# A change to a kernel

A Trainium2 kernel in Tile for eight cores. Each change is traced through the code before it is run; then its result is given, and at the end why.

## The inputs

From the reference program:

~~~python
kernel_name = 'mk_early_fusion_d1_tok_img1024_r4_28f49a'
~~~

The reference program's inputs, by name, type and shape, before any split over the cores:

~~~text
x: bfloat16 [8, 1024, 256, 4]
txt: bfloat16 [8, 32, 256]
L0_tok_conv_w: bfloat16 [1024, 4]
L0_tok_conv_b: bfloat16 [1024]
L0_tok_read: bfloat16 [4]
L0_attn_Wq: bfloat16 [256, 256]
L0_attn_bq: bfloat16 [256]
L0_attn_Wk: bfloat16 [256, 256]
L0_attn_bk: bfloat16 [256]
L0_attn_Wv: bfloat16 [256, 256]
L0_attn_bv: bfloat16 [256]
L0_attn_Wo: bfloat16 [256, 256]
L0_attn_bo: bfloat16 [256]
L0_attn_m: bfloat16 [16]
L0_ffn_Wg: bfloat16 [8, 256]
L0_ffn_W1: bfloat16 [8, 256, 1024]
L0_ffn_b1: bfloat16 [8, 1024]
L0_ffn_W2: bfloat16 [8, 1024, 256]
L0_ffn_b2: bfloat16 [8, 256]
~~~

## The kernel

This version passes the check below. Parts that the changes do not touch are left out, as marked.

~~~python
import numpy as np
import ml_dtypes
import concourse.bass as bass
import concourse.tile as tile
from concourse import mybir
from concourse.libnrt import (
    TRN2_NUM_CORES_PER_NODE,
    PhysicalAddress,
    get_dma_mask_from_physical,
    logical_to_physical_core_id,
)
from concourse.kernels.custom_comms.operand import DstId, remote_transfer
BF = mybir.dt.bfloat16
F32 = mybir.dt.float32
F16 = mybir.dt.float16
U16 = mybir.dt.uint16
U32 = mybir.dt.uint32
I32 = mybir.dt.int32
A = mybir.AluOpType
# ... lines 20 to 26 stand in the diff
NODE = TRN2_NUM_CORES_PER_NODE
def input_shard_spec():
    b = ("core_a", "core_b", "hbm")
    return {"x": (b, None, None, None), "txt": (b, None, None)}
def rank0_sends(node_id_4):
    phys = [logical_to_physical_core_id(lg, node_id_4, trn_type="TRN2") for lg in range(NODE)]
    progs = {}
    for lg, ps in enumerate(phys):
        dst = phys[lg - lg % 8]
        progs[ps] = (lg % 8, dst, get_dma_mask_from_physical(ps, dst))
    return tuple(progs[p] for p in range(NODE))
def kernel(tc, ins, outs):
    nc = tc.nc
    V, S_, G, T = nc.vector, nc.scalar, nc.gpsimd, nc.tensor
    out = outs[0]
    ins = {k: v[tuple(slice(None) for _ in v.shape)] for k, v in ins.items()}
    p = np.arange(128)
    cbh = {}
    parts = []
    def add(name, a):
        cbh[name] = (sum(q.shape[1] for q in parts), a.shape[1])
# ... lines 48 to 72 stand in the diff
    inc_all = sum(bin(m).count("1") for r, d, m in rank0_sends(0)[:8] if r != 0)
    from contextlib import ExitStack
    with ExitStack() as st:
        cst = st.enter_context(tc.sbuf_pool(name="cst", bufs=1))
        wk = st.enter_context(tc.sbuf_pool(name="wk", bufs=2))
        pa = tc.sbuf_pool(name="pa", bufs=1)
        pa_ = pa.__enter__()
        xd = ins["x"].rearrange("b t d v -> (b t) (d v)").rearrange("(i p) c -> p i c", p=128)
        xall = pa_.tile([128, 8, 1024], BF, name="xall")
        zw = cst.tile([128, 512], BF, name="zw")
# ... lines 83 to 88 stand in the diff
        wo = cst.tile([128, 2, 256], BF, name="wo")
        brow = cst.tile([1, 1024], BF, name="brow")
        onesr = cst.tile([1, 512], BF, name="onesr")
        mrow = cst.tile([128, 16], BF, name="mrow")
        stg = pa_.tile([98, 128], BF, name="stg")
# ... lines 94 to 112 stand in the diff
        nc.sync.dma_start(stg[0:64, :], ins["L0_ffn_b1"].rearrange("e (m p) -> (e m) p", p=128))
        nc.sync.dma_start(stg[64:80, :], ins["L0_ffn_b2"].rearrange("e (m p) -> (e m) p", p=128))
        nc.sync.dma_start(stg[80:82, :], ins["L0_attn_bq"].rearrange("(m p) -> m p", p=128))
        nc.sync.dma_start(stg[82:98, :], ins["L0_ffn_Wg"].rearrange("e (m p) -> (e m) p", p=128))
        for e in range(NE):
            nc.sync.dma_start(w1[:, e], ins["L0_ffn_W1"][e].rearrange("(c p) h -> p c h", p=128))
            nc.sync.dma_start(w2[:, e], ins["L0_ffn_W2"][e].rearrange("(m p) d -> p m d", p=128))
        V.memset(onesr[:], 1.0)
        def cbs(n):
            o, w = cbl[n]
            return cb[:, o : o + w]
        def cfs(n):
            o, w = cfl[n]
            return cf[:, o : o + w]
        ident = cbs("ident")
        ones = cbs("ones")
        h = cst.tile([128, 9, 256], F32, name="h")
        h2 = h
# ... lines 131 to 162 stand in the diff
        V.tensor_scalar(mrd[:], cbs("mask32"), readp[:], None, op0=A.mult)
        hbp = pp.tile([128, 256], F32, tag="hp", name="hp", bufs=2)
        for k in range(8):
            T.matmul(hbp[:, k * 32 : k * 32 + 32], lhsT=cbT[:, k : k + 1].to_broadcast([128, 128]), rhs=mrd[:], start=True, stop=True)
        hb = pa_.tile([128, 256], F32, name="hb")
        V.tensor_copy(hb[:], hbp[:])
        cvals = cst.tile([128, 6], F32, name="cvals")
        for j, v in enumerate((float(np.e), 1056.0, -0.5, 1e-5, 1e-30)):
            V.memset(cvals[:, j : j + 1], v)
        ec, c1056, cmh, ceps, ctiny = (cvals[:, j : j + 1] for j in range(5))
        mm = cst.tile([128, 2, 8], F32, name="mm")
        V.tensor_tensor(mm[:], mrow[:].rearrange("p (a b) -> p a b", a=2), cfs("m8").unsqueeze(1).to_broadcast([128, 2, 8]), op=A.mult)
        sc = cst.tile([128, 2], F32, name="sc")
        V.tensor_reduce(sc[:], mm[:], axis=AX.X, op=A.add)
        V.tensor_scalar(sc[:], sc[:], -1.0, 80.0, op0=A.mult, op1=A.min)
        G.tensor_tensor(sc[:], ec.to_broadcast([128, 2]), sc[:], op=A.pow)
        V.tensor_scalar(sc[:], sc[:], 1.0, None, op0=A.add)
        V.reciprocal(sc[:], sc[:])
        V.tensor_scalar(sc[:], sc[:], -1.0, None, op0=A.mult)
# ... lines 182 to 188 stand in the diff
            V.bn_aggr(mv[0:P, :], bs[0:P, :])
            rs = wk.tile([128, 1], F32, name="rs", bufs=4)
            if act:
                S_.activation(rs[0:P, :], mv[0:P, 1:2], AF.Abs_reciprocal_sqrt, bias=ceps[0:P])
# ... lines 193 to 200 stand in the diff
            T.transpose(stp[:], stg[:], ident[0:98, 0:98])
            bT = cst.tile([128, 82], F32, name="bT")
            V.tensor_copy(bT[:], stp[:, 0:82])
            wgT = cst.tile([128, 8, 2], BF, name="wgT")
            V.tensor_copy(wgT[:].rearrange("p e c -> p (e c)"), stp[:, 82:98])
            return bT, wgT
        def tile_a(i):
            P = 128 if i < 8 else 32
            t0 = i * 128
            if i < 8:
                tp = pp.tile([128, 8, 128], BF, tag="tp", name="tp", bufs=2)
                for k in range(8):
                    T.transpose(tp[:, k, :], xall[:, i, k * 128 : k * 128 + 128], ident)
                S_.activation(xT[:, 0:4, 3 + t0 : 131 + t0], tp[:, 0:4, :], AF.Copy)
                V.tensor_copy(xT[:, 4:8, 3 + t0 : 131 + t0], tp[:, 4:8, :])
                yield
                hp = pp.tile([128, 256], F32, tag="hp", name="hp", bufs=2)
                for k in range(8):
                    for j in range(4):
                        T.matmul(hp[:, k * 32 : k * 32 + 32], lhsT=xT[:, k, t0 + j : t0 + j + 128], rhs=Sm[:, k * 4 + j, :], start=j == 0, stop=j == 3)
                V.tensor_tensor(h[:, i, :], hp[:], hb[:], op=A.add)
# ... lines 222 to 228 stand in the diff
                T.transpose(tp[:, c, 0:P], hn[0:P, c * 128 : c * 128 + 128], ident[0:P, 0:P])
            S_.activation(hnT[:, :, t0 : t0 + P], tp[:, :, 0:P], AF.Copy)
            yield
            kv = pp.tile([128, 512], F32, tag="kv", name="kv", bufs=2)
            T.matmul(kv[0:P, :], lhsT=ones[0:1, 0:P], rhs=brow[:, 0:512], start=True, stop=False)
            for c in range(2):
                T.matmul(kv[0:P, :], lhsT=hnT[:, c, t0 : t0 + P], rhs=wqkv[:, c, 0:512], start=False, stop=c == 1)
            sq = pa_.tile([128, 256], BF, name="sq", bufs=2)
            S_.activation(sq[0:P, :], kv[0:P, 0:256], AF.Square)
            ssq = wk.tile([128, 16], F32, name="ssq")
            V.tensor_reduce(ssq[0:P, :], sq[0:P, :].rearrange("p (a b) -> p a b", b=16), axis=AX.X, op=A.add)
            inv = wk.tile([128, 16], F32, name="inv")
            V.tensor_scalar(ssq[0:P, :], ssq[0:P, :], 1e-24, None, op0=A.max)
            S_.activation(inv[0:P, :], ssq[0:P, :], AF.Abs_reciprocal_sqrt)
            vv = pa_.tile([128, 256], BF, name="vv", bufs=2)
            S_.activation(vv[0:P, :], kv[0:P, 256:512], AF.Copy)
            yield
            kh = pa_.tile([128, 256], BF, name="kh", bufs=2)
            V.tensor_tensor(
                kh[0:P, :].rearrange("p (a b) -> p a b", b=16),
                kv[0:P, 0:256].rearrange("p (a b) -> p a b", b=16),
                inv[0:P, :].unsqueeze(2).to_broadcast([P, 16, 16]),
                op=A.mult,
            )
            yield
            for c in range(2):
                T.matmul(kvacc[:, c, :], lhsT=vv[0:P, c * 128 : c * 128 + 128], rhs=kh[0:P, c * 128 : c * 128 + 128],
                         start=False, stop=i == 7 and c == 1, skip_group_check=True)
        def q_block(t0, N):
            for f in range(2):
                qp = pp.tile([128, 512], F32, tag="tp", name="qp", bufs=2)
                T.matmul(qp[:, 0:N], lhsT=brow[:, 768 + f * 128 : 896 + f * 128], rhs=onesr[:, 0:N], start=True, stop=False)
# ... lines 261 to 271 left out
        def prep_gen():
# ... lines 273 to 275 left out
            prep["bT"], prep["wgT"] = late_prep()
# ... lines 277 to 279 left out
        starts.append((2, tile_a(8)))
        starts.append((9, q_block(0, 512)))
        starts.append((11, q_block(512, 512)))
        starts.append((12, q_block(1024, 32)))
        starts.append((5, prep_gen()))
        starts.sort(key=lambda t: t[0])
        live, tick = [], 0
        while starts or live:
            while starts and starts[0][0] <= tick:
                live.append(starts.pop(0)[1])
            for gen in list(live):
                try:
                    next(gen)
                except StopIteration:
                    live.remove(gen)
            tick += 1
        bT, wgT = prep["bT"], prep["wgT"]
        b1T, b2T = bT[:, 0:64], bT[:, 64:80]
        kvm = pa_.tile([128, 2, 128], BF, name="kvm")
        for c in range(2):
            V.scalar_tensor_tensor(kvm[:, c, :], kvacc[:, c, :], sc[:, c : c + 1], cbs("blk16"), op0=A.mult, op1=A.mult)
        M = cst.tile([128, 2, 256], BF, name="M")
        for c in range(2):
            mp = pp.tile([128, 256], F32, tag="hp", name="hp", bufs=2)
            T.matmul(mp[:], lhsT=kvm[:, c, :], rhs=wo[:, c, :], start=True, stop=True)
            V.tensor_copy(M[:, c, :], mp[:])
        psA.__exit__(None, None, None)
        pa.__exit__(None, None, None)
        pd = st.enter_context(tc.sbuf_pool(name="pd", bufs=1, reuse_waits="tile"))
# ... lines 309 to 418 stand in the diff
            V.scalar_tensor_tensor(th[:], th[:], 1.0, dn[:], op0=A.add, op1=A.mult)
            z = pt([128, nt], F32, "z")
            V.tensor_reduce(z[:], th[:, :, 0:8], axis=AX.X, op=A.add)
# ... lines 422 to 438 stand in the diff
                nt = d["nt"]
                tots.append((d["pos"][:, nt, :], d["pos"][:, 2 * nt + 1, :]))
            (a0, a), (b0, b) = tots
            cnt = cst.tile([128, 2, 8], F32, name="cnt")
            g1 = cst.tile([128, 8], F32, name="g1c1")
            V.tensor_tensor(g1[:], a, a0, op=A.subtract)
            g2 = cst.tile([128, 8], F32, name="g2c1")
            V.tensor_tensor(g2[:], b, b0, op=A.subtract)
            V.tensor_tensor(cnt[:, 0, :], a0, b0, op=A.add)
# ... lines 448 to 457 stand in the diff
            cm = cst.tile([128, 8, 2, 8], F32, name="cm")
            V.tensor_tensor(cm[:].rearrange("p r c e -> p r (c e)"), ca[:].rearrange("p r c e -> p r (c e)"), ltm[:].unsqueeze(2).to_broadcast([128, 8, 16]), op=A.mult)
            base = cst.tile([128, 2, 8], F32, name="base")
            V.tensor_reduce(base[:].rearrange("p c e -> p (c e)"), cm[:].rearrange("p r c e -> p (c e) r"), axis=AX.X, op=A.add)
# ... lines 462 to 467 stand in the diff
                V.tensor_tensor(adj[:, 1, :], base[:, 1, :], (a0, b0)[k], op=A.subtract)
                if k == 0:
                    V.tensor_copy(adj[:, 0, :], base[:, 0, :])
                else:
                    V.tensor_tensor(adj[:, 0, :], base[:, 0, :], a0, op=A.add)
                    V.tensor_tensor(adj[:, 1, :], adj[:, 1, :], g1[:], op=A.add)
                sl = cst.tile([128, 2, nt, 8], F32, name=f"sl{k}")
# ... lines 475 to 541 stand in the diff
                        T.transpose(tp[0:P, k, c, :], ygb[:, b * 128 : b * 128 + P, c], ident)
# ... lines 543 to 552 stand in the diff
                rank, dst, mask = rank0_sends(arm.node_id_4 & 1)[arm.pa.phys]
                if rank == 0:
                    cc.wait_inc(sem, inc_all, acquire=[recv[:, :, t0:t1, :]])
                else:
                    pa2 = PhysicalAddress.from_phys(dst)
                    cc.remote_dma_fused([
# ... lines 559 to 581 stand in the diff
~~~

## The check

Each version is built for the chip and then run in the instruction-level simulator with its race detector on. The run must end, and the outputs must be finite and agree with the reference within bounds. A version can fail by a data race, a semaphore race, a deadlock, NaN or inf, wrong values, a read of memory that it has not written, or a refusal by the build. The simulator fills memory that was never written with NaN and refuses most reads of bytes that still belong to an earlier tile. Tile gives a tile its slot at its first write; tiles of one tag take their slots in the order in which the code first writes them, while other ready work may be reordered; a deadlock over slots is found when the kernel is built. The race detector takes semaphore waits and drains, with what follows from them, as order. Queue order serves between TensorE's matmuls and transposes, except in the row-tile case below; on another engine it does not order a compute instruction's write after an earlier compute instruction's read, whatever the distance. It also counts as data races, when nothing orders them, two engines on one PSUM bank and 32-partition quadrant, reads included; two matmuls from different row tiles of one tiling mode into one bank and quadrant; and two Pool instructions in which different Q7 cores both read or both write the same 16 partitions, the cores being counted from each operand's start partition. A wait on an engine's compute instruction covers its earlier compute instructions. Most reads of SBUF or PSUM bytes last written under another tensor's name are refused, padding included.

## Change 1, to the kernel above

~~~diff
--- before.py
+++ after.py
@@ -20,7 +20,9 @@
 AF = mybir.ActivationFunctionType
 AX = mybir.AxisListType
 ET = mybir.EngineType
-CAP = 336
+CAP = 320
+CAPS = 336
+YN = 1104 + CAPS
 CAPG = 2218.0
 NE = 8
 GROUPS = [list(range(0, 4)), list(range(4, 9))]
@@ -48,25 +50,27 @@
         parts.append(np.asarray(a, np.float32))
     add("ident", np.eye(128))
     add("mask32", (p[:, None] // 4 == np.arange(32)[None]))
+    add("m4", (p[:, None] % 4 == np.arange(4)[None]))
+    na0 = sum(q.shape[1] for q in parts)
     add("blk16", (p[:, None] // 16 == p[None] // 16))
     add("tri", (p[:, None] < p[None]))
     add("ones", np.ones((128, 128)))
-    add("zero", np.zeros((128, 256)))
+    add("ecaps", np.tile(CAPS * np.arange(8.0), (128, 1)))
     cb_np = np.concatenate(parts, 1).astype(ml_dtypes.bfloat16)
     cbl = dict(cbh)
     cbh.clear()
     parts.clear()
-    add("iota16a", np.tile(16.0 * np.arange(NE * CAP // 16), (128, 1)))
     add("iota16", np.tile(np.arange(16.0), (128, 1)))
     add("iota8", np.tile(np.arange(8.0), (128, 1)))
     add("rsel", (p[:, None] % 16 == p[None] % 16))
     add("m8", (p[:, None] // 16 == np.arange(8)[None]))
-    add("m4", (p[:, None] % 4 == np.arange(4)[None]))
     add("tokid", p[:, None] + 128.0 * np.arange(5)[None])
     add("lt8", np.tile((np.arange(8)[None] < np.arange(8)[:, None]).reshape(1, 64), (128, 1)))
     add("ones1", np.ones((128, 128)))
     cf_np = np.concatenate(parts, 1).astype(np.float32)
     cfl = dict(cbh)
+    ch_np = np.tile(16.0 * np.arange(NE * CAPS // 16), (128, 1)).astype(np.float16)
+    ch_d = nc.inline_tensor(ch_np, name="ch")
     cb_d = nc.inline_tensor(cb_np, name="cb")
     cf_d = nc.inline_tensor(cf_np, name="cf")
     same = rank0_sends(0) == rank0_sends(1)
@@ -83,6 +87,7 @@
         V.memset(zw[:], 0.0)
         cb = cst.tile([128, cb_np.shape[1]], BF, name="cb")
         cvs = pa_.tile([8, 640], BF, name="cvs")
+        iota16a = cst.tile([128, NE * CAPS // 16], F16, name="iota16a")
         rd = pa_.tile([128, 4], BF, name="rd")
         cf = cst.tile([128, cf_np.shape[1]], F32, name="cf")
         wqkv = pa_.tile([128, 2, 768], BF, name="wqkv")
@@ -94,19 +99,22 @@
         txt = pa_.tile([32, 256], BF, name="txt")
         w1 = cst.tile([128, NE, 2, 1024], BF, name="w1")
         w2 = cst.tile([128, NE, 8, 256], BF, name="w2")
-        S_.dma_start(cb[:], cb_d[:])
-        nc.sync.dma_start(xall[:, 0, :], xd[:, 0, :])
         S_.dma_start(cvs[:, 0:512], ins["L0_tok_conv_w"].rearrange("(k p) j -> k (p j)", k=8))
-        nc.sync.dma_start(xall[:, 1, :], xd[:, 1, :])
+        S_.dma_start(cb[:, 0:na0], cb_d[:, 0:na0])
         G.dma_start(rd[:], ins["L0_tok_read"].partition_broadcast(128))
-        G.dma_start(cf[:], cf_d[:])
-        G.dma_start(cvs[:, 512:640], ins["L0_tok_conv_b"].rearrange("(k p) -> k p", k=8))
+        for i in (0, 1):
+            nc.sync.dma_start(xall[:, i, :], xd[:, i, :])
+        S_.dma_start(cvs[:, 512:640], ins["L0_tok_conv_b"].rearrange("(k p) -> k p", k=8))
         G.dma_start(txt[:], ins["txt"].rearrange("b t d -> (b t) d"))
         G.dma_start(mrow[:], ins["L0_attn_m"].partition_broadcast(128))
-        for i in (2, 4, 6):
-            nc.sync.dma_start(xall[:, i : i + 2, :], xd[:, i : i + 2, :])
+        G.dma_start(cb[:, na0:], cb_d[:, na0:])
+        G.dma_start(cf[:], cf_d[:])
+        G.dma_start(iota16a[:], ch_d[:])
+        nc.sync.dma_start(xall[:, 2:4, :], xd[:, 2:4, :])
         for j, n in enumerate(("L0_attn_Wk", "L0_attn_Wv", "L0_attn_Wq")):
             nc.sync.dma_start(wqkv[:, :, j * 256 : (j + 1) * 256], ins[n].rearrange("(c p) f -> p c f", p=128))
+        for i in (4, 6):
+            nc.sync.dma_start(xall[:, i : i + 2, :], xd[:, i : i + 2, :])
         for j, n in enumerate(("L0_attn_bk", "L0_attn_bv", "L0_attn_bo", "L0_attn_bq")):
             nc.sync.dma_start(brow[:, j * 256 : (j + 1) * 256], ins[n].unsqueeze(0))
         nc.sync.dma_start(wo[:], ins["L0_attn_Wo"].rearrange("(c p) f -> p c f", p=128))
@@ -131,32 +139,36 @@
         hnT = pa_.tile([128, 2, 1056], BF, name="hnT")
         qhT = cst.tile([128, 2, 1056], BF, name="qhT")
         recv = cst.tile([128, 7, 9, 256], BF, name="recv")
-        G.memset(recv[:].rearrange("p a b c -> p (a b c)").bitcast(U32), 0)
         xT = pa_.tile([128, 8, 1028], BF, name="xT")
         V.memset(xT[:, :, 0:4], 0.0)
         psA = tc.psum_pool(name="psA", bufs=1)
         pp = psA.__enter__()
         st.enter_context(tc.manual_schedule())
-        kvacc = pp.tile([128, 2, 128], F32, name="kvacc")
-        for _ in range(24):
-            T.matmul(kvacc[:].rearrange("p a b -> p (a b)"), lhsT=zw[:, 0:128], rhs=zw[:, 0:256], start=True, stop=True)
+        kvb = pp.tile([128, 512], F32, name="kvb")
+        kvacc = kvb[:, 0:256].rearrange("p (a b) -> p a b", a=2)
+        def warm(n, N=512):
+            for _ in range(n):
+                T.matmul(kvb[:, 0:N], lhsT=zw[:, 0:128], rhs=zw[:, 0:N], start=True, stop=True)
+        warm(10)
         cvp = pp.tile([128, 5, 8], BF, tag="misc", name="misc", bufs=1)
         for j in range(5):
             src = cvs[:, 0:512].rearrange("k (p j) -> k p j", j=4)[:, :, j] if j < 4 else cvs[:, 512:640]
             T.transpose(cvp[:, j, :], src, ident[0:8, 0:8])
         rp = cst.tile([128, 4], F32, name="rp")
-        V.tensor_tensor(rp[:], rd[:], cfs("m4"), op=A.mult)
+        V.tensor_tensor(rp[:], rd[:], cbs("m4"), op=A.mult)
         readp = cst.tile([128, 1], F32, name="readp")
         V.tensor_reduce(readp[:], rp[:], axis=AX.X, op=A.add)
         cwr = pa_.tile([128, 8, 4], F32, name="cwr")
         V.tensor_scalar(cwr[:], cvp[:, 0:4, :].rearrange("p j k -> p k j"), readp[:], None, op0=A.mult)
         Sm = pa_.tile([128, 32, 32], BF, name="Sm")
-        V.tensor_tensor(
-            Sm[:],
-            cbs("mask32").unsqueeze(1).to_broadcast([128, 32, 32]),
-            cwr[:].rearrange("p k j -> p (k j)").unsqueeze(2).to_broadcast([128, 32, 32]),
-            op=A.mult,
-        )
+        for q, eng in ((0, V), (1, G)):
+            eng.tensor_tensor(
+                Sm[:, q * 16 : q * 16 + 16, :],
+                cbs("mask32").unsqueeze(1).to_broadcast([128, 16, 32]),
+                cwr[:, q * 4 : q * 4 + 4, :].rearrange("p k j -> p (k j)").unsqueeze(2).to_broadcast([128, 16, 32]),
+                op=A.mult,
+            )
+        warm(12)
         cbT = cst.tile([128, 8], BF, name="cbT")
         V.tensor_copy(cbT[:], cvp[:, 4, :])
         mrd = pa_.tile([128, 32], BF, name="mrd")
@@ -182,7 +194,7 @@
         G.tensor_tensor(sc[:], c1056.to_broadcast([128, 2]), sc[:], op=A.pow)
         rep16 = cst.tile([16, 128], F16, name="rep16")
         V.tensor_copy(rep16[:], cfs("rsel")[0:16, :])
-        def layernorm(src, dst, P, act):
+        def layernorm(src, dst, P, act, eng):
             bs = wk.tile([128, 6], F32, name="bs", bufs=4)
             V.bn_stats(bs[0:P, :], src)
             mv = wk.tile([128, 2], F32, name="mv", bufs=4)
@@ -193,8 +205,15 @@
             else:
                 V.tensor_scalar(rs[0:P, :], mv[0:P, 1:2], 1e-5, None, op0=A.add)
                 G.tensor_tensor(rs[0:P, :], rs[0:P, :], cmh[0:P], op=A.pow)
-            V.tensor_scalar(dst, src, mv[0:P, 0:1], rs[0:P, :], op0=A.subtract, op1=A.mult)
-        T.matmul(kvacc[:].rearrange("p a b -> p (a b)"), lhsT=cbs("zero")[0:1, 0:128], rhs=cbs("zero")[0:1, 0:256], start=True, stop=False, skip_group_check=True)
+            if eng is S_:
+                nm = wk.tile([128, 1], F32, name="nm", bufs=4)
+                V.scalar_tensor_tensor(nm[0:P, :], mv[0:P, 0:1], -1.0, rs[0:P, :], op0=A.mult, op1=A.mult)
+                S_.activation(dst, src, AF.Identity, bias=nm[0:P, :], scale=rs[0:P, :])
+            else:
+                eng.tensor_scalar(dst, src, mv[0:P, 0:1], rs[0:P, :], op0=A.subtract, op1=A.mult)
+        G.memset(recv[:].rearrange("p a b c -> p (a b c)").bitcast(U32), 0)
+        dact = cst.tile([128, 1], F32, name="dact")
+        T.matmul(kvb[:, 0:256], lhsT=zw[0:1, 0:128], rhs=zw[0:1, 0:256], start=True, stop=False, skip_group_check=True)
         G.tensor_copy(h[0:32, 8, :], txt[:])
         def late_prep():
             stp = pp.tile([128, 98], BF, tag="misc", name="misc", bufs=1)
@@ -222,7 +241,7 @@
             else:
                 G.tensor_copy(h[0:32, 8, :], txt[:])
             hn = wk.tile([128, 256], BF, name="hn")
-            layernorm(h[0:P, i, :], hn[0:P, :], P, True)
+            layernorm(h[0:P, i, :], hn[0:P, :], P, True, G if i < 6 else V)
             yield
             tp = pp.tile([128, 2, 128], BF, tag="misc", name="misc", bufs=1)
             for c in range(2):
@@ -309,110 +328,144 @@
         ps = st.enter_context(tc.psum_pool(name="psB", bufs=1, reuse_waits="tile"))
         cnt_all = cst.tile([1, 8, 16], F32, name="cnt_all")
         cc = st.enter_context(tc.collective(replica_groups=[list(range(8))], shared_outs=[recv[:], cnt_all[:]], sems=3))
-        def phase_b(g):
+        ys = []
+        yps = []
+        for k in range(2):
+            y = pd.tile([128, YN], U32, name=f"y{k}")
+            G.memset(y[:], 0)
+            ys.append(y)
+            yp = ps.tile([128, 512], F32, name=f"yp{k}")
+            T.matmul(yp[:], lhsT=zw[0:1, 0:128], rhs=zw[0:1, 0:512], start=True, stop=True)
+            yps.append(yp)
+        def misc(shape, dt):
+            return ps.tile(shape, dt, tag="misc", name="misc", bufs=2)
+        def group(g):
             tiles = GROUPS[g]
             nt = len(tiles)
             ntok = sum(128 if i < 8 else 32 for i in tiles)
-            hn2T = pd.tile([128, 576], U32, name="hn2T", bufs=2)
-            hb16 = hn2T[:].bitcast(BF).rearrange("p (t c) -> p t c", c=2)
-            lg = pd.tile([128, nt, 8], F32, name=f"lg{g}")
-            mx = pd.tile([128, nt, 8], F32, name=f"mx{g}")
-            ix = pd.tile([128, nt, 8], U32, name=f"ix{g}")
+            d = dict(g=g, tiles=tiles, nt=nt, ntok=ntok, nb=2 * nt)
+            hn2T = pd.tile([128, 576], U32, tag="hn2T", name="hn2T", bufs=2)
+            mk = lambda n, shape, dt: d.__setitem__(n, pd.tile(shape, dt, name=f"{n}{g}"))
+            d["hn2T"] = hn2T
+            mk("lg", [128, nt, 8], F32)
+            mk("mx", [128, nt, 8], F32)
+            mk("ix", [128, nt, 8], U32)
+            mk("oh", [128, 2, nt + 1, 8], BF)
+            mk("idx", [128, NE * CAPS // 16 + 2], U16)
+            mk("cidx", [128, 2 * nt * 8 + 8], U16)
+            G.memset(d["oh"][:, :, nt, :], 0.0)
+            G.memset(d["idx"][:, NE * CAPS // 16 :], 0)
+            G.memset(d["cidx"][:, 2 * nt * 8 :], 0)
             if 8 in tiles:
-                V.memset(lg[:, nt - 1, :], 0.0)
-                V.memset(mx[:, nt - 1, :], 0.0)
-                V.memset(ix[:, nt - 1, :], 1000)
-            for ti, i in enumerate(tiles):
-                P = 128 if i < 8 else 32
-                t0 = i * 128
-                ap = ps.tile([128, 256], F32, name="misc", bufs=2)
-                T.matmul(ap[0:P, :], lhsT=ones[0:1, 0:P], rhs=brow[:, 512:768], start=True, stop=False)
-                for c in range(2):
-                    T.matmul(ap[0:P, :], lhsT=qhT[:, c, t0 : t0 + P], rhs=M[:, c, :], start=False, stop=c == 1)
-                V.tensor_tensor(h2[0:P, i, :], ap[0:P, :], h[0:P, i, :], op=A.add)
-                hn = wk.tile([128, 256], BF, name="hn")
-                layernorm(h2[0:P, i, :], hn[0:P, :], P, g == 0)
-                tp = ps.tile([128, 2, 128], BF, name="misc", bufs=2)
-                for c in range(2):
-                    T.transpose(tp[:, c, 0:P], hn[0:P, c * 128 : c * 128 + 128], ident[0:P, 0:P])
-                S_.activation(hb16[:, ti * 128 : ti * 128 + P, :], tp[:, :, 0:P].rearrange("p c t -> p t c"), AF.Copy)
-                lp = ps.tile([128, 8], F32, name="misc", bufs=2)
-                for c in range(2):
-                    T.matmul(lp[0:P, :], lhsT=hb16[:, ti * 128 : ti * 128 + P, c], rhs=wgT[:, :, c], start=c == 0, stop=c == 1)
-                V.tensor_copy(lg[0:P, ti, :], lp[0:P, :])
-                V.max(mx[0:P, ti, :], lg[0:P, ti, :])
-                V.max_index(ix[0:P, ti, :], mx[0:P, ti, :], lg[0:P, ti, :])
-            return dict(g=g, nt=nt, ntok=ntok, hn2T=hn2T, lg=lg, mx=mx, ix=ix, tiles=tiles)
+                G.memset(d["lg"][:, nt - 1, :], 0.0)
+                G.memset(d["mx"][:, nt - 1, :], 0.0)
+                G.memset(d["ix"][:, nt - 1, :], 1000)
+            return d
+        def tile_b(d, ti):
+            i = d["tiles"][ti]
+            hb16 = d["hn2T"][:].bitcast(BF).rearrange("p (t c) -> p t c", c=2)
+            lg, mx, ix = d["lg"], d["mx"], d["ix"]
+            P = 128 if i < 8 else 32
+            t0 = i * 128
+            ap = misc([128, 256], F32)
+            T.matmul(ap[0:P, :], lhsT=ones[0:1, 0:P], rhs=brow[:, 512:768], start=True, stop=False)
+            for c in range(2):
+                T.matmul(ap[0:P, :], lhsT=qhT[:, c, t0 : t0 + P], rhs=M[:, c, :], start=False, stop=c == 1)
+            V.tensor_tensor(h2[0:P, i, :], ap[0:P, :], h[0:P, i, :], op=A.add)
+            hn = wk.tile([128, 256], BF, name="hn")
+            layernorm(h2[0:P, i, :], hn[0:P, :], P, True, S_ if ti % 2 else V)
+            yield
+            tp = misc([128, 2, 128], BF)
+            for c in range(2):
+                T.transpose(tp[:, c, 0:P], hn[0:P, c * 128 : c * 128 + 128], ident[0:P, 0:P])
+            S_.activation(hb16[:, ti * 128 : ti * 128 + P, :], tp[:, :, 0:P].rearrange("p c t -> p t c"), AF.Copy)
+            yield
+            lp = misc([128, 8], F32)
+            for c in range(2):
+                T.matmul(lp[0:P, :], lhsT=hb16[:, ti * 128 : ti * 128 + P, c], rhs=wgT[:, :, c], start=c == 0, stop=c == 1)
+            V.tensor_copy(lg[0:P, ti, :], lp[0:P, :])
+            V.max(mx[0:P, ti, :], lg[0:P, ti, :])
+            V.max_index(ix[0:P, ti, :], mx[0:P, ti, :], lg[0:P, ti, :])
         def phase_c(d):
-            g, nt = d["g"], d["nt"]
-            nb = 2 * nt
-            lg, mx = d["lg"], d["mx"]
+            g, nt, nb = d["g"], d["nt"], d["nb"]
+            n2 = nb + 2
+            lg, mx, oh = d["lg"], d["mx"], d["oh"]
             pt = lambda shape, dt, n: pd.tile(shape, dt, name=f"{n}{g}")
+            bc4 = lambda ap, k: ap.unsqueeze(1).unsqueeze(1).to_broadcast([128, 2, nt, k])
             ei = pt([128, 2, nt], F32, "ei")
             V.tensor_copy(ei[:], d["ix"][:, :, 0:2].rearrange("p i c -> p c i"))
-            oh = pt([128, 2, nt + 1, 8], BF, "oh")
-            V.memset(oh[:, :, nt, :], 0.0)
-            V.tensor_tensor(oh[:, :, 0:nt, :], cfs("iota8").unsqueeze(1).unsqueeze(1).to_broadcast([128, 2, nt, 8]),
-                            ei[:].unsqueeze(3).to_broadcast([128, 2, nt, 8]), op=A.is_equal)
+            V.tensor_tensor(oh[:, :, 0:nt, :], bc4(cfs("iota8"), 8), ei[:].unsqueeze(3).to_broadcast([128, 2, nt, 8]), op=A.is_equal)
+            yield
             ohf = oh[:].rearrange("p c i e -> p (c i) e")
-            n2 = nb + 2
-            pp_ = ps.tile([128, n2, 8], F32, name="misc", bufs=2)
-            T.matmul(pp_[:].rearrange("p b e -> p (b e)"), lhsT=cbs("tri"), rhs=ohf.rearrange("p b e -> p (b e)"), start=True, stop=False, skip_group_check=True)
+            pq = misc([128, n2, 8], F32)
+            T.matmul(pq[:].rearrange("p b e -> p (b e)"), lhsT=cbs("tri"), rhs=ohf.rearrange("p b e -> p (b e)"), start=True, stop=False, skip_group_check=True)
             real = [b for b in range(n2) if b % (nt + 1) != nt]
             for b in real:
-                w = n2 - 1 - b
-                T.matmul(pp_[:, b + 1 :, :], lhsT=ones, rhs=ohf[:, b, :].unsqueeze(1).to_broadcast([128, w, 8]),
-                         start=False, stop=b == real[-1], skip_group_check=True)
-            pos = pt([128, n2, 8], F32, "pos")
-            V.tensor_copy(pos[:], pp_[:])
-            ne = pt([128, 8], I32, "ne")
-            V.tensor_scalar(ne[:], pos[:, n2 - 1, :], 1.0, float(CAP), op0=A.max, op1=A.min)
+                T.matmul(pq[:, b + 1 :, :], lhsT=ones, rhs=ohf[:, b, :].unsqueeze(1).to_broadcast([128, n2 - 1 - b, 8]), start=False, stop=False, skip_group_check=True)
+            for c in range(2):
+                T.matmul(pq[:, c * (nt + 1) : c * (nt + 1) + nt, :], lhsT=ones[0:1, :], rhs=cbs("ecaps")[0:1, :].unsqueeze(1).to_broadcast([1, nt, 8]),
+                         start=False, stop=c == 1, skip_group_check=True)
+            ecap = pt([128, 2, nt], F32, "ecap")
+            V.tensor_scalar(ecap[:], ei[:], float(CAPS), float(CAP), op0=A.mult, op1=A.add)
+            yield
             sel = pt([128, n2, 8], F32, "sel")
-            V.tensor_tensor(sel[:], pos[:], ohf, op=A.mult)
-            psel = pt([128, n2], F32, "psel")
-            V.tensor_reduce(psel[:], sel[:], axis=AX.X, op=A.add)
-            p2 = psel[:].rearrange("p (c i) -> p c i", c=2)[:, :, 0:nt]
-            ov = pt([128, 2, nt], F32, "ov")
-            V.tensor_scalar(ov[:], p2, float(CAP), 1e6, op0=A.is_ge, op1=A.mult)
-            slot = pt([128, 2, nt], F32, "slot")
-            V.scalar_tensor_tensor(slot[:], ei[:], float(CAP), p2, op0=A.mult, op1=A.add)
-            V.tensor_tensor(slot[:], slot[:], ov[:], op=A.add)
+            V.tensor_tensor(sel[:], pq[:], ohf, op=A.mult)
+            psel = pt([128, 2, nt + 1], F32, "psel")
+            V.tensor_reduce(psel[:].rearrange("p c i -> p (c i)"), sel[:], axis=AX.X, op=A.add)
+            sraw = psel[:, :, 0:nt]
             sli = pt([128, 2, nt], I32, "sli")
-            V.tensor_copy(sli[:], slot[:])
+            V.tensor_tensor(sli[:], sraw, ecap[:], op=A.min)
             lo = pt([128, 2, nt], I32, "lo")
             V.tensor_scalar(lo[:], sli[:], 15, None, op0=A.bitwise_and)
             hi = pt([128, 2, nt], F32, "hi")
-            V.tensor_tensor(hi[:], slot[:], lo[:], op=A.subtract)
-            na = NE * CAP // 16
+            V.tensor_tensor(hi[:], sli[:], lo[:], op=A.subtract)
             ohb = pt([128, 2, nt, 16], F16, "ohb")
-            V.tensor_tensor(ohb[:], cfs("iota16").unsqueeze(1).unsqueeze(1).to_broadcast([128, 2, nt, 16]),
-                            lo[:].unsqueeze(3).to_broadcast([128, 2, nt, 16]), op=A.is_equal)
+            V.tensor_tensor(ohb[:], bc4(cfs("iota16"), 16), lo[:].unsqueeze(3).to_broadcast([128, 2, nt, 16]), op=A.is_equal)
             V.tensor_tensor(ohb[:], ohb[:], cfs("tokid")[:, 0:nt].unsqueeze(1).unsqueeze(3).to_broadcast([128, 2, nt, 16]), op=A.mult)
-            ip = ps.tile([16, na], F32, name="misc", bufs=2)
+            na = NE * CAPS // 16
+            ohas = []
             for b in range(nb):
-                c, i = b // nt, b % nt
-                oha = wk.tile([128, na], F16, name="oha")
-                V.tensor_scalar(oha[:], cfs("iota16a"), hi[:, c, i : i + 1], None, op0=A.is_equal)
-                T.matmul(ip[:], lhsT=ohb[:, c, i, :], rhs=oha[:], start=b == 0, stop=b == nb - 1)
+                oha = pd.tile([128, na], F16, tag="oha", name="oha", bufs=10)
+                (G if b % 4 == 3 else V).tensor_scalar(oha[:], iota16a[:], hi[:, b // nt, b % nt : b % nt + 1], None, op0=A.is_equal)
+                ohas.append(oha)
+            pos = pt([128, n2, 8], F32, "pos")
+            V.tensor_copy(pos[:], pq[:])
+            ne = pt([128, 8], I32, "ne")
+            V.tensor_scalar(ne[:], pos[:, n2 - 1, :], 1.0, float(CAP), op0=A.max, op1=A.min)
+            yield
+            ip = misc([16, na], F32)
+            for b in range(nb):
+                T.matmul(ip[:], lhsT=ohb[:, b // nt, b % nt, :], rhs=ohas[b][:], start=b == 0, stop=b == nb - 1)
             i16 = pt([16, na], F16, "i16")
-            V.tensor_copy(i16[:], ip[:])
-            ip2 = ps.tile([128, na], F32, name="misc", bufs=2)
+            S_.activation(i16[:], ip[:], AF.Copy)
+            yield
+            ip2 = misc([128, na], F32)
             T.matmul(ip2[:], lhsT=rep16[:], rhs=i16[:], start=True, stop=True)
-            idx = pt([128, na + 2], U16, "idx")
-            V.memset(idx[:, na:], 0)
-            V.tensor_copy(idx[:, 0:na], ip2[:])
-            xs = pd.tile([128, NE * CAP], U32, name="xs", bufs=2)
+            idx = d["idx"]
+            V.tensor_scalar(idx[:, 0:na], ip2[:], float(d["ntok"] - 1), None, op0=A.min)
+            xs = pd.tile([128, NE * CAPS], U32, tag="xs", name="xs", bufs=2)
             for k in range(4):
-                a0 = k * 2 * CAP // 16
-                G.indirect_copy(xs[:, k * 2 * CAP : (k + 1) * 2 * CAP], d["hn2T"][:, 0 : d["ntok"]], idx[:, a0 : a0 + 2 * CAP // 16 + 1], True)
-            m1, m2 = mx[:, :, 0], mx[:, :, 1]
-            df = pt([128, nt, 8], F32, "df")
-            V.tensor_tensor(df[:], lg[:], mx[:, :, 0:1].to_broadcast([128, nt, 8]), op=A.subtract)
-            e2 = pt([128, nt, 10], F32, "e2")
-            V.tensor_copy(e2[:, :, 0:8], df[:])
+                a0 = k * 2 * CAPS // 16
+                G.indirect_copy(xs[:, k * 2 * CAPS : (k + 1) * 2 * CAPS], d["hn2T"][:, 0 : d["ntok"]], idx[:, a0 : a0 + 2 * CAPS // 16 + 1], True)
+            d.update(xs=xs, pos=pos, ne=ne)
+            yield
+            olt = pt([128, 2, nt, 8], BF, "olt")
+            V.tensor_tensor(olt[:], ei[:].unsqueeze(3).to_broadcast([128, 2, nt, 8]), bc4(cfs("iota8"), 8), op=A.is_lt)
+            yield
+            of = misc([128, 8], F32)
+            for b in range(nb):
+                T.matmul(of[:], lhsT=ones, rhs=olt[:, b // nt, b % nt, :], start=b == 0, stop=b == nb - 1)
+            off = pt([128, 8], I32, "off")
+            V.tensor_copy(off[:], of[:])
+            d["off"] = off
+            offd = pt([128, 8], F32, "offd")
+            V.tensor_tensor(offd[:], of[:], cbs("ecaps"), op=A.subtract)
+            yield
+            e2 = pt([128, nt, 9], F32, "e2")
+            V.tensor_tensor(e2[:, :, 0:8], lg[:], mx[:, :, 0:1].to_broadcast([128, nt, 8]), op=A.subtract)
             V.tensor_tensor(e2[:, :, 8], mx[:, :, 1], mx[:, :, 0], op=A.subtract)
             th = pt([128, nt, 9], F32, "th")
-            S_.activation(th[:], e2[:, :, 0:9], AF.Tanh, scale=0.5)
+            S_.activation(th[:], e2[:], AF.Tanh, scale=0.5)
             dn = pt([128, nt, 9], F32, "dn")
             V.tensor_scalar(dn[:], th[:], -1.0, 1.0, op0=A.mult, op1=A.add)
             V.reciprocal(dn[:], dn[:])
@@ -422,17 +475,25 @@
             gt = pt([128, 2, nt], F32, "gt")
             V.reciprocal(gt[:, 0, :], z[:])
             V.tensor_tensor(gt[:, 1, :], gt[:, 0, :], th[:, :, 8], op=A.mult)
-            cl = pt([128, 2, nt], F32, "cl")
-            V.tensor_scalar(cl[:], slot[:], float(NE * CAP - 1), None, op0=A.min)
-            rs_ = pt([128, nb, 8], F32, "rsx")
-            V.tensor_tensor(rs_[:], cfs("m8").unsqueeze(1).to_broadcast([128, nb, 8]),
-                            cl[:].rearrange("p c i -> p (c i)").unsqueeze(2).to_broadcast([128, nb, 8]), op=A.mult)
-            cp = ps.tile([128, nb * 8], F32, name="misc", bufs=2)
-            T.matmul(cp[:], lhsT=cfs("rsel"), rhs=rs_[:].rearrange("p b a -> p (b a)"), start=True, stop=True)
-            cidx = pt([128, nb * 8 + 8], U16, "cidx")
-            V.memset(cidx[:, nb * 8 :], 0)
-            V.tensor_copy(cidx[:, 0 : nb * 8], cp[:])
-            d.update(oh=oh, pos=pos, ne=ne, psel=psel, p2=p2, gt=gt, xs=xs, cidx=cidx, ov=ov, nb=nb)
+            yield
+            p2 = pt([128, 2, nt], F32, "p2")
+            V.scalar_tensor_tensor(p2[:], ei[:], -float(CAPS), sraw, op0=A.mult, op1=A.add)
+            ov = pt([128, 2, nt], F32, "ov")
+            V.tensor_scalar(ov[:], p2[:], float(CAP), 1e6, op0=A.is_ge, op1=A.mult)
+            osel = pt([128, 2, nt, 8], F32, "osel")
+            V.tensor_tensor(osel[:], oh[:, :, 0:nt, :], bc4(offd[:], 8), op=A.mult)
+            cs = pt([128, 2, nt], F32, "cs")
+            V.tensor_reduce(cs[:], osel[:], axis=AX.X, op=A.add)
+            V.tensor_tensor(cs[:], cs[:], sraw, op=A.add)
+            yield
+            rsx = pt([128, nb, 8], F32, "rsx")
+            V.tensor_tensor(rsx[:], cfs("m8").unsqueeze(1).to_broadcast([128, nb, 8]),
+                            cs[:].rearrange("p c i -> p (c i)").unsqueeze(2).to_broadcast([128, nb, 8]), op=A.mult)
+            yield
+            cp = misc([128, nb * 8], F32)
+            T.matmul(cp[:], lhsT=cfs("rsel"), rhs=rsx[:].rearrange("p b a -> p (b a)"), start=True, stop=True)
+            V.tensor_scalar(d["cidx"][:, 0 : nb * 8], cp[:], 1103.0, None, op0=A.min)
+            d.update(p2=p2, gt=gt, ov=ov)
         def drops(ds):
             tots = []
             for d in ds:
@@ -448,10 +509,13 @@
             V.tensor_tensor(cnt[:, 1, :], g1[:], g2[:], op=A.add)
             inc = cc.remote_dma_broadcast_einops(cnt_all[:], cnt[0:1].rearrange("p c e -> p (c e)"), remote_sem=cc.sems[0], repeat="R p f -> S p R f")
             cc.wait_inc(cc.sems[0], inc, acquire=[cnt_all[:]])
-            cps = ps.tile([128, 128], F32, name="misc", bufs=2)
+            for _ in range(14):
+                yield
+            cps = misc([128, 128], F32)
             T.matmul(cps[:], lhsT=cfs("ones1")[0:1, :], rhs=cnt_all[:].rearrange("p r f -> p (r f)"), start=True, stop=True)
             ca = cst.tile([128, 8, 2, 8], F32, name="ca")
             V.tensor_copy(ca[:].rearrange("p r c e -> p (r c e)"), cps[:])
+            yield
             pid = V.partition_id()
             ltm = cst.tile([128, 8], F32, name="ltm")
             V.tensor_copy(ltm[:], cfs("lt8")[:, bass.ds(pid * 8, 8)])
@@ -462,6 +526,7 @@
             t0 = cst.tile([128, 8], F32, name="tall0")
             V.tensor_reduce(t0[:], ca[:, :, 0, :].rearrange("p r e -> p e r"), axis=AX.X, op=A.add)
             V.tensor_tensor(base[:, 1, :], base[:, 1, :], t0[:], op=A.add)
+            yield
             for k, d in enumerate(ds):
                 nt = d["nt"]
                 adj = cst.tile([128, 2, 8], F32, name=f"adj{k}")
@@ -475,67 +540,66 @@
                 V.tensor_tensor(sl[:], d["oh"][:, :, 0:nt, :], adj[:].unsqueeze(2).to_broadcast([128, 2, nt, 8]), op=A.mult)
                 rk = cst.tile([128, 2, nt], F32, name=f"rk{k}")
                 V.tensor_reduce(rk[:], sl[:], axis=AX.X, op=A.add)
-                V.tensor_tensor(rk[:], rk[:], d["p2"], op=A.add)
+                V.tensor_tensor(rk[:], rk[:], d["p2"][:], op=A.add)
                 V.tensor_tensor(rk[:], rk[:], d["ov"][:], op=A.add)
                 V.scalar_tensor_tensor(d["gt"][:], rk[:], CAPG, d["gt"][:], op0=A.is_lt, op1=A.mult)
-        regs = {}
-        def widths(d, e):
-            g = d["g"]
-            r = {}
-            sl = d["ne"][0:1, e : e + 1]
-            j = e % 4
-            rp_ = T.value_load(sl, min_val=1, max_val=CAP)
-            P1, P2 = T.shape_register(2 * j), T.shape_register(2 * j + 1)
-            T.move_shape([P1, P2], [[(1, rp_)], [(2, rp_)]])
-            ra = S_.value_load(sl, min_val=1, max_val=CAP)
-            A1 = S_.shape_register(j)
-            S_.move_shape([A1], [[(1, ra)]])
-            rv = V.value_load(sl, min_val=1, max_val=CAP)
-            V1, V2 = V.shape_register(2 * j), V.shape_register(2 * j + 1)
-            V.move_shape([V1, V2], [[(1, rv)], [(2, rv)]])
-            return P1, P2, A1, V1, V2
+                yield
         def ffn(d):
             g = d["g"]
             xs = d["xs"][:].bitcast(BF).rearrange("p (s c) -> p s c", c=2)
-            y = pd.tile([128, NE * CAP], U32, name="y", bufs=1)
-            V.memset(y[:], 0)
-            yb = y[:].bitcast(BF).rearrange("p (s c) -> p s c", c=2)
-            prev = None
+            yb = ys[g][:].bitcast(BF).rearrange("p (s c) -> p s c", c=2)
+            def load_width(e):
+                sl = d["ne"][0:1, e : e + 1]
+                j = e % 4
+                rp_ = T.value_load(sl, min_val=1, max_val=CAP)
+                P1, P2 = T.shape_register(2 * j), T.shape_register(2 * j + 1)
+                T.move_shape([P1, P2], [[(1, rp_)], [(2, rp_)]])
+                ra = S_.value_load(sl, min_val=1, max_val=CAP)
+                A1 = S_.shape_register(j)
+                S_.move_shape([A1], [[(1, ra)]])
+                return P1, P2, A1
             def f2(pv, dc):
-                e, hT, R = pv
-                P1, P2, A1, V1, V2 = R
-                yp = ps.tile([128, 512], F32, name="yp", bufs=2)
+                e, hT, (P1, P2, A1) = pv
+                yp = yps[dc]
                 for m in range(8):
                     T.matmul(yp[:, 0:CAP].shape_from_register(P1), lhsT=w2[:, e, m, dc * 128 : dc * 128 + 128], rhs=hT[:, m, :].shape_from_register(P1), start=m == 0, stop=m == 7)
-                V.tensor_scalar(yb[:, e * CAP : (e + 1) * CAP, dc].shape_from_register(V2), yp[:, 0:CAP].shape_from_register(V1), b2T[:, 2 * e + dc : 2 * e + dc + 1], None, op0=A.add)
+                if dc == 0:
+                    d["ro"] = V.value_load(d["off"][0:1, e : e + 1], min_val=0, max_val=1088)
+                V.tensor_scalar(yb[:, bass.ds(d["ro"], CAP), dc], yp[:, 0:CAP], b2T[:, 2 * e + dc : 2 * e + dc + 1], None, op0=A.add)
+            prev = None
             for e in range(NE):
-                R = widths(d, e)
-                P1, P2, A1, V1, V2 = R
-                hT = pd.tile([128, 8, CAP], BF, name="hT", bufs=2)
+                R = load_width(e)
+                P1, P2, A1 = R
+                hT = pd.tile([128, 8, CAP], BF, tag="hT", name="hT", bufs=2)
                 for m in range(8):
-                    acc = ps.tile([128, 512], F32, name="acc", bufs=4)
+                    acc = ps.tile([128, 512], F32, tag="acc", name="acc", bufs=4)
                     for c in range(2):
-                        T.matmul(acc[:, 0:CAP].shape_from_register(P1), lhsT=w1[:, e, c, m * 128 : m * 128 + 128], rhs=xs[:, e * CAP : (e + 1) * CAP, c].shape_from_register(P2), start=c == 0, stop=c == 1)
+                        T.matmul(acc[:, 0:CAP].shape_from_register(P1), lhsT=w1[:, e, c, m * 128 : m * 128 + 128], rhs=xs[:, e * CAPS : e * CAPS + CAP, c].shape_from_register(P2), start=c == 0, stop=c == 1)
                     S_.activation(hT[:, m, :].shape_from_register(A1), acc[:, 0:CAP].shape_from_register(A1), AF.Gelu, bias=b1T[:, e * 8 + m : e * 8 + m + 1])
                     if prev is not None and m % 4 == 3:
                         f2(prev, m // 4)
+                    yield
                 prev = (e, hT, R)
             f2(prev, 0)
             f2(prev, 1)
-            d["y"] = y
         def combine(d):
             g, nt, nb = d["g"], d["nt"], d["nb"]
             tiles = d["tiles"]
-            n = nb * 128
-            yg = pd.tile([128, 1280], U32, name="yg")
+            yg = pd.tile([128, 1280], U32, name=f"yg{g}")
             L = 528 if nt == 4 else 576
+            ny = 1040 if nt == 4 else 1104
             for s in (0, nt * 128):
-                G.indirect_copy(yg[:, s : s + L], d["y"][:], d["cidx"][:, s // 16 : s // 16 + L // 16 + 1], True)
+                G.indirect_copy(yg[:, s : s + L], ys[g][:, 0:ny], d["cidx"][:, s // 16 : s // 16 + L // 16 + 1], True)
             ygb = yg[:].bitcast(BF).rearrange("p (s c) -> p s c", c=2)
             fin = pd.tile([128, nt, 256], BF, name=f"fin{g}")
+            if 8 in tiles:
+                G.memset(fin[32:64, nt - 1, :], 0.0)
+                G.memset(fin[64:128, nt - 1, :], 0.0)
+            for _ in range(16 if g == 0 else 0):
+                yield
             for ti, i in enumerate(tiles):
                 P = 128 if i < 8 else 32
-                tp = ps.tile([128, 2, 2, 128], BF, name="misc", bufs=2)
+                tp = misc([128, 2, 2, 128], BF)
                 for k in range(2):
                     b = k * nt + ti
                     for c in range(2):
@@ -543,10 +607,8 @@
                 tmp = wk.tile([128, 256], F32, name="tmp")
                 V.scalar_tensor_tensor(tmp[0:P, :], tp[0:P, 0].rearrange("p c d -> p (c d)"), d["gt"][0:P, 0, ti : ti + 1], h2[0:P, i, :], op0=A.mult, op1=A.add)
                 V.scalar_tensor_tensor(fin[0:P, ti, :], tp[0:P, 1].rearrange("p c d -> p (c d)"), d["gt"][0:P, 1, ti : ti + 1], tmp[0:P, :], op0=A.mult, op1=A.add)
-            if 8 in tiles:
-                G.memset(fin[32:64, nt - 1, :], 0.0)
-                G.memset(fin[64:128, nt - 1, :], 0.0)
-            d["fin"] = fin
+                yield
+                yield
             t0, t1 = tiles[0], tiles[-1] + 1
             sem = cc.sems[1 + g]
             for arm in tc.SwitchCoreId([ET.Pool], n=NODE if same else 4 * NODE):
@@ -559,23 +621,54 @@
                         remote_transfer(dst_ids=[DstId(rid=pa2.rid, pnc=pa2.pnc)], dma_engine_mask=mask, remote_sem=sem.sem,
                                         src=fin[:], dst=recv[:, rank - 1, t0:t1, :])
                     ])
-            q = [nc.sync, nc.scalar]
+            q = [nc.sync] if g == 0 else [nc.sync, nc.scalar]
+            full = [i for i in tiles if i < 8]
+            nf = len(full)
             for r in range(8):
-                src = fin if r == 0 else recv
-                full = [i for i in tiles if i < 8]
-                nf = len(full)
                 o = out[r, full[0] * 128 : full[0] * 128 + nf * 128, :].rearrange("(i p) d -> p i d", p=128)
-                s = fin[:, 0:nf, :] if r == 0 else recv[:, r - 1, t0 : t0 + nf, :]
-                q[r % 2].dma_start(o, s)
-                if 8 in tiles:
-                    s = fin[0:32, nt - 1, :] if r == 0 else recv[0:32, r - 1, 8, :]
-                    q[r % 2].dma_start(out[r, 1024:1056, :], s)
-        ds = []
-        for g in range(2):
-            d = phase_b(g)
-            phase_c(d)
-            ds.append(d)
-        drops(ds)
-        for g in range(2):
-            ffn(ds[g])
-            combine(ds[g])
+                q[r % len(q)].dma_start(o, fin[:, 0:nf, :] if r == 0 else recv[:, r - 1, t0 : t0 + nf, :])
+            if 8 in tiles:
+                q[0].dma_start(out[0, 1024:1056, :], fin[0:32, nt - 1, :])
+                q[-1].dma_start(out[1:8, 1024:1056, :].rearrange("r p d -> p r d"), recv[0:32, :, 8, :])
+        def step(gen):
+            try:
+                next(gen)
+                return True
+            except StopIteration:
+                return False
+        ds = [group(0), group(1)]
+        jobs = [tile_b(d, ti) for d in ds for ti in range(d["nt"])]
+        live, started = [], 0
+        c0 = phase_c(ds[0])
+        done0, n0 = 0, ds[0]["nt"]
+        while started < len(jobs) or live:
+            if started < len(jobs):
+                live.append((started, jobs[started]))
+                started += 1
+            if done0 >= n0:
+                step(c0)
+            for t in list(live):
+                if not step(t[1]):
+                    live.remove(t)
+                    done0 += t[0] < n0
+        while step(c0):
+            pass
+        f = ffn(ds[0])
+        side = [phase_c(ds[1]), drops(ds)]
+        k = 0
+        while step(f):
+            k += 1
+            if k % 3 == 0 and side and not step(side[0]):
+                side.pop(0)
+        f = ffn(ds[1])
+        side.append(combine(ds[0]))
+        k = 0
+        while step(f):
+            k += 1
+            if k % 2 == 0 and side and not step(side[0]):
+                side.pop(0)
+        while side:
+            if not step(side[0]):
+                side.pop(0)
+        for _ in combine(ds[1]):
+            pass
~~~

### Trace

1. Hunks in order.
- Constants: `CAP` 336 → 320, with new `CAPS = 336` and `YN = 1104 + CAPS` = 1440.
- Constant tables: `m4` moves to bf16, `ecaps` is added, `zero` is dropped, and `iota16a` becomes an F16 inline tensor.
- Loads: `cb` is split at `na0`, and queues and order change.
- Prologue: `kvb` is a full bank with `warm`, `Sm` is split over V and G, and `layernorm` gains `eng`.
- `recv` memset moves later; `dact` is created.
- `phase_b` becomes `group` + `tile_b`; `ys`, `yps` and `misc` are added in pool psB.
- `phase_c` is rewritten: slots, `idx`, `off`, `cidx`.
- `drops` becomes a generator; `ffn` writes y at a register offset; `combine` reads `ys[g]`.
- The driver interleaves the generators.

2. PSUM banks. psA: `kvb` 1, `misc` 1, `hp` 2, `tp` 2, `kv` 2, which is 8. psB: `yp0`, `yp1`, `misc` 2, `acc` 4, which is 8. `kvb` is [128,512] F32 = 2 KiB, one bank. The Trainium skill's PSUM page gives 8 banks of 2 KiB, so both pools fit exactly.

3. Split loads of `cb`. `ident`, `mask32` and `m4` lie below `na0` and come on `S_`; `blk16`, `tri`, `ones` and `ecaps` lie above and come on `G`. The two column ranges cover the whole tile, and each is a write under the name `cb`. The reads `cbs("m4")` and `ident[0:8, 0:8]` come after the first part. Closed.

4. Zero start of `kvacc`. `T.matmul(kvb[:, 0:256], lhsT=zw[0:1, 0:128], rhs=zw[0:1, 0:256], start=True, stop=False` replaces the `cbs("zero")` operand. `zw` is memset to 0. The Trainium skill says a first matmul clears the bits over its bank and quadrants, and then overwrites; the later `start=False` matmuls add onto 0. The warm-up matmuls stand earlier on TensorE. Closed.

5. Does `ffn` read unwritten columns of `yp`? The matmuls write only the first `ne[e]` columns, while V reads `yp[:, 0:CAP]`, 320 columns. `T.matmul(yp[:], lhsT=zw[0:1, 0:128], rhs=zw[0:1, 0:512], start=True, stop=True)` wrote all 512 columns first, and later tails hold earlier experts' finite sums. Closed.

6. The compact y. `off[e]` counts tokens whose expert is below e. Expert 0 writes [0, 320). If it has 130 tokens, expert 1 writes [130, 450), replacing the tail. The last possible start, 1088, ends at 1408 ≤ 1440. Group 1 has 544 tokens, so two choices make 1088 entries, below `ny` = 1104; group 0 has 1024 below 1040. Expert order on V makes later writes win, with Tile ordering the overlaps. Closed.

7. Operand values in `phase_c`. `ecaps` is 336·e in bf16: 2352 = 147·16, and 147 needs 8 bits, so it is exact. `ne` reads `pos[:, n2 - 1, :]`, and the `ecaps` matmuls cover rows c·(nt+1) to c·(nt+1)+nt−1 only, so the total rows stay plain counts. `tots` likewise.

8. Slots of real tokens. Take expert 2 at position 5: `pq` holds 672 + 5 = 677, `sel` picks it through the one-hot, and `sraw` = 677. `ecap` = 2·336 + 320 = 992, so `sli` = 677, `lo` = 5, `hi` = 672. `oha` compares with multiples of 16, so one entry matches. Tokens past 320 land on 336·e + 320, a column `ffn` never reads. Real tokens are right.

9. Do the padded rows of tile 8 stay out of the index? Group 1 has tiles 4 to 8, nt = 5. Rows 32..127 of the last tile keep `G.memset(d["ix"][:, nt - 1, :], 1000)`, since `max_index` writes `0:P` with P = 32. So `ei` = 1000 there and `oh` is all zero. Before the change, `slot` was `ei*CAP + p2` = 336000, matching nothing in `iota16a`.

10. The new lines for those rows: `V.tensor_tensor(sel[:], pq[:], ohf, op=A.mult)` gives pq·0 = 0, the reduction gives `sraw` = 0, and `V.tensor_tensor(sli[:], sraw, ecap[:], op=A.min)` gives min(0, 336000 + 320) = 0. Hence `lo` = 0 and `hi` = 0. The marker 1000 enters only `ecap`, the upper bound, and no longer reaches the slot.

11. Followed on. `ohb` at column 0 becomes 1 and is then multiplied by `tokid` = p + 512. `oha` for that block equals 1 at column 0, because `iota16a` begins at 0. In the matmuls into `ip`, partitions 32..127 add to `ip[0, 0]` in both c = 0 and c = 1: 2·(96·512 + Σp). Σp for 32..127 is 96·79.5 = 7632, so the addition is 2·56784 = 113568, besides the real token in slot 0.

12. `i16 = pt([16, na], F16, "i16")` with `S_.activation(i16[:], ip[:], AF.Copy)` narrows 113568 to fp16, whose largest finite value is 65504. The value becomes inf. The next matmul, `T.matmul(ip2[:], lhsT=rep16[:], rhs=i16[:]`, multiplies `i16[0,0]` by `rep16[0, p]`: 1 where p % 16 = 0, giving inf, and 0 elsewhere, giving 0·inf = NaN. So column 0 of `ip2` is inf or NaN on all partitions.

13. Does the clamp rescue it? `V.tensor_scalar(idx[:, 0:na], ip2[:], float(d["ntok"] - 1), None, op0=A.min)` makes 543 of inf on partitions 0, 16, …. On the others the result of min with NaN, written as U16, cannot be a right token: it is 543, 0 or some other number. Column 0 of `idx` on 16 partitions serves slots 0..15, so up to sixteen expert-0 tokens of group 1 get wrong rows. The clamp comes after the non-finite values, and cannot restore them. Should the narrowing saturate instead, slot 0 alone would still be wrong, and that is finite.

14. Other spots. `dact` is never written or read. V and G write disjoint halves of `Sm`. `pq` keeps its `misc` slot across one yield; its readers `sel` and `pos` both stand in the next stage, and `tile_b` releases its `misc` tiles within their own stages. `cs` for padded rows is 0, a legal `cidx`. `fin` rows 32..127 are zeroed before the send. SBUF growth is modest: y about 0.75 KiB, `yg` 5 KiB, `oha` about 2 KiB.

15. Weighing. The fault is certain on every schedule and on every core, since it depends only on tile 8 having 32 rows. It is first met as inf in `i16` and NaN in `ip2`, ahead of any wrong output. No race or deadlock was found. The forecast is a non-finite value on the way; if intermediates were not examined, the same fault would show as finite wrong outputs.

Verdict before the run: it produces NaN or inf (chance of passing: 6 in 100).

### Result

The version produced NaN or inf.

~~~text
concourse.bass_interp.WorkerFailure: Worker process crashed during simulation: 1 (exit code 1), 2 (exit code 1), 3 (exit code 1), 4 (exit code 1), 5 (exit code 1), 6 (exit code 1), 7 (exit code 1), 8 (exit code 1)
Worker 1 raised bass_rust.NonfiniteError: i161_1510 has 1 nonfinite elements, 0.03720238095238095%
(The other workers' errors are in this exception's `raised`, and on stderr.)
~~~

## Trying a fix

Steps 9 to 12 found it: `i161` is group 1's `i16`, and 0.0372% of 16·168 elements is the one element `i16[0, 0]`, overfilled by tile 8's padded rows. Those rows must contribute nothing; zeroing their `ohb` entries supplies that whatever slot the min gives.

~~~diff
--- before.py
+++ after.py
@@ -423,4 +423,7 @@
             V.tensor_tensor(ohb[:], bc4(cfs("iota16"), 16), lo[:].unsqueeze(3).to_broadcast([128, 2, nt, 16]), op=A.is_equal)
             V.tensor_tensor(ohb[:], ohb[:], cfs("tokid")[:, 0:nt].unsqueeze(1).unsqueeze(3).to_broadcast([128, 2, nt, 16]), op=A.mult)
+            if 8 in d["tiles"]:
+                V.memset(ohb[32:64, :, nt - 1, :], 0.0)
+                V.memset(ohb[64:128, :, nt - 1, :], 0.0)
             na = NE * CAPS // 16
             ohas = []
~~~

Partitions 32 to 127 of the last block now multiply by zero in both choices, so `ip[0, 0]` holds only the real token and fits fp16. No tile or PSUM space is added, and Tile orders the memsets between the multiply and the matmuls. The message counted a single bad element, so no overflow column was non-finite. What remains is a fault further on, in the compact y, the combine or the sends, which the stop had hidden; passing is still likelier. Chance of passing: 77 in 100.

The patched version passed the check.

The pass confirms that zero weights on the padded rows remove the non-finite element and that it hid no other fault for these inputs; the patched version was not run on a chip. The message's count covers only group 1's `i16` on worker 1. That no overflow column was non-finite in the other group or on the other cores follows from the pass, not from that message. The patch cures the fault and keeps all of the change, for two small memsets. The overflow column 336·e + 320 stays open: 192 overflowing group 0 tokens, 320 to 511, would sum to 79776, above fp16's range.

## Why change 1 failed

The deciding rule is the code's arithmetic: `A.min` makes the marker 1000 only an upper bound, so a row whose `sraw` is 0 lands in slot 0 with its full `tokid` weight. Before the change, `slot` = 1000·336 + 0 = 336000 matched no `iota16a` entry, which kept these rows out.

On a chip (not run) the printed code shows harm too: with inf or a saturated 65504, the clamp to 543 gives slot 0 of expert 0 the wrong token, unless that slot is empty or really holds token 543. The 0·inf products probably spoil slots 1 to 15 as well.

The trace in hindsight. The forecast was right, by the right cause. Steps 9 to 12 decided it. Recounted, 7632, 56784, 113568 and 543 hold.

Step 1 is false in "`ys`, `yps` and `misc` are added in pool psB": `ys` comes from `pd.tile`, in SBUF. Of `misc` only the helper is new, for psB had tiles named `misc` before. Step 14's "`oha` about 2 KiB" is 8 more slots of 336 bytes, each padded to 352, 2816 bytes, 2.75 KiB.

The result settles the doubts of steps 13 and 15: the narrowing gives a nonfinite value, not saturation, in the simulator, and intermediates are examined. Step 10's "enters only `ecap`" is too narrow: `ei` also feeds `oh`, whose zeros make `sraw` 0, and `olt` and `p2`. Step 13 guesses the minimum of NaN and 543, and its "cannot be a right token" is too strong, since a slot may really hold token 543.

To carry over. When a slot computation is rewritten with a clamp, follow the marker value of padded rows through it: check that they still match no slot or carry weight 0, and size the sum against the narrow type that receives it.
